# Order of the VectorE steady-state loop around the block-product evacuation and the final combine

A Trainium2 kernel in raw Bass, reviewed for correctness before it was run.

## The reference

~~~python
import numpy as np
import jax
import jax.numpy as jnp
def _softmax(x, axis=-1):
    return jax.nn.softmax(x, axis=axis)
def _gelu(x):
    return jax.nn.gelu(x, approximate=True)
def _silu(x):
    return jax.nn.silu(x)
def _sigmoid(x):
    return jax.nn.sigmoid(x)
def _layernorm(x, axis=-1, eps=1e-05):
    m = jnp.mean(x, axis=axis, keepdims=True)
    v = jnp.var(x, axis=axis, keepdims=True)
    return (x - m) / jnp.sqrt(v + eps)
def _scatter_add(tgt, idx, src, axis=0):
    return tgt.at[idx].add(src)
def _segment_sum(src, seg, n):
    return jax.ops.segment_sum(src, seg, n)
kernel_name = 'mk_xattn_ffn_d1_seqx_r4_ac5f2b'
def setup_inputs(seed: int=0):
    np.random.seed(seed)
    _w = jnp.asarray
    def _rec_inputs():
        import jax
        import jax.numpy as jnp
        _rk = jax.random.key(seed)
        x = -0.0002928 + 1 * jax.random.normal(jax.random.fold_in(_rk, 1), (128, 128, 256), jnp.float32)
        _lenS = 128 - jax.random.randint(jax.random.fold_in(_rk, 7), (128,), 0, max(1, 128 // 4) + 1, jnp.int32)
        _lenS2 = 128 - jax.random.randint(jax.random.fold_in(_rk, 8), (128,), 0, max(1, 128 // 4) + 1, jnp.int32)
        _ctx_1024P = jax.random.normal(jax.random.fold_in(_rk, 11), (128, 16, 256), jnp.float32)
        _ctx_1024c = jax.random.dirichlet(jax.random.fold_in(_rk, 511), 0.3 * jnp.ones((16,), jnp.float32), (128, 128))
        _ctx_1024t = jnp.einsum('bsk,bkd->bsd', _ctx_1024c, _ctx_1024P)
        _ctx_1024t = _ctx_1024t * jax.lax.rsqrt(jnp.mean(jnp.square(_ctx_1024t)) + 1e-12) * 0.953939
        ctx_1024 = -1.39393e-06 + 0.999914 * (_ctx_1024t + 0.3 * jax.random.normal(jax.random.fold_in(_rk, 611), (128, 128, 256), jnp.float32))
        return (x, ctx_1024)
    x, ctx_1024 = _rec_inputs()
    def _L0_xattn_setup():
        import jax, jax.numpy as jnp
        import numpy as np
        import math
        B, T, E, H = (2, 512, 256, 16)
        D = E // H
        key = jax.random.key(seed)
        ks = jax.random.split(key, 8)
        s = 1.0 / math.sqrt(E)
        return {'input': jax.random.normal(ks[0], (B, T, E), jnp.float32), 'encoded_features': jax.random.normal(ks[1], (B, T, E), jnp.float32), 'Wq': jax.random.normal(ks[2], (E, E), jnp.float32) * s, 'bq': jnp.zeros((E,), jnp.float32), 'Wkv': jax.random.normal(ks[3], (E, 2 * E), jnp.float32) * s, 'bkv': jnp.zeros((2 * E,), jnp.float32), 'Wo': jax.random.normal(ks[4], (E, E), jnp.float32) * s, 'bo': jnp.zeros((E,), jnp.float32)}
    _L0_xattn_all = _L0_xattn_setup()
    _L0_xattn_in = {k: v for k, v in _L0_xattn_all.items() if k in ('Wq', 'bq', 'Wkv', 'bkv', 'Wo', 'bo')}
    del _L0_xattn_all
    def _L0_ffn_setup():
        import jax, jax.numpy as jnp
        import numpy as np
        CAPACITY_RATIO = 0.75
        key = jax.random.key(seed)
        k1, k2, k3 = jax.random.split(key, 3)
        B, L, D = (4, 2048, 256)
        x = jax.random.normal(k1, (B, L, D), dtype=jnp.float32)
        w_router = jax.random.normal(k2, (D,), dtype=jnp.float32) * 0.02
        w_block = jax.random.normal(k3, (D, D), dtype=jnp.float32) * 0.02
        return {'x': x, 'w_router': w_router, 'w_block': w_block}
    _L0_ffn_all = _L0_ffn_setup()
    _L0_ffn_in = {k: v for k, v in _L0_ffn_all.items() if k in ('w_router', 'w_block')}
    del _L0_ffn_all
    return {'x': x, 'ctx_1024': ctx_1024, 'L0_xattn_Wq': _L0_xattn_in['Wq'], 'L0_xattn_bq': _L0_xattn_in['bq'], 'L0_xattn_Wkv': _L0_xattn_in['Wkv'], 'L0_xattn_bkv': _L0_xattn_in['bkv'], 'L0_xattn_Wo': _L0_xattn_in['Wo'], 'L0_xattn_bo': _L0_xattn_in['bo'], 'L0_ffn_w_router': _L0_ffn_in['w_router'], 'L0_ffn_w_block': _L0_ffn_in['w_block']}
def reference(x, ctx_1024, L0_xattn_Wq, L0_xattn_bq, L0_xattn_Wkv, L0_xattn_bkv, L0_xattn_Wo, L0_xattn_bo, L0_ffn_w_router, L0_ffn_w_block):
    import jax
    import jax.numpy as jnp
    def _L0_xattn_ref(input, encoded_features, Wq, bq, Wkv, bkv, Wo, bo):
        import jax, jax.numpy as jnp
        import numpy as np
        import math
        B, T, E, H = (2, 512, 256, 16)
        D = E // H
        b, tq, _ = input.shape
        tk = encoded_features.shape[1]
        q = (input @ Wq + bq).reshape(b, tq, H, D).transpose(0, 2, 1, 3)
        kv = (encoded_features @ Wkv + bkv).reshape(b, tk, 2, H, D).transpose(2, 0, 3, 1, 4)
        k, v = (kv[0], kv[1])
        scores = jnp.einsum('bhqd,bhkd->bhqk', q, k) / math.sqrt(D)
        attn = jax.nn.softmax(scores, axis=2)
        out = jnp.einsum('bhqk,bhkd->bhqd', attn, v)
        out = out.transpose(0, 2, 1, 3).reshape(b, tq, H * D)
        return out @ Wo + bo
    def _L0_ffn_ref(x, w_router, w_block):
        import jax, jax.numpy as jnp
        import numpy as np
        CAPACITY_RATIO = 0.75
        B, L, D = x.shape
        k = max(1, int(L * CAPACITY_RATIO))
        scores = jnp.einsum('bld,d->bl', x, w_router)
        _, top_idx = jax.lax.top_k(scores, k)
        selected = jnp.take_along_axis(x, top_idx[:, :, None], axis=1)
        processed = jax.nn.gelu(jnp.einsum('bkd,de->bke', selected, w_block))
        batch_idx = jnp.arange(B)[:, None]
        out = x.at[batch_idx, top_idx].set(processed)
        return out
    x = x + _L0_xattn_ref(_layernorm(x, axis=-1), ctx_1024, L0_xattn_Wq, L0_xattn_bq, L0_xattn_Wkv, L0_xattn_bkv, L0_xattn_Wo, L0_xattn_bo)
    x = x + _L0_ffn_ref(_layernorm(x, axis=-1), L0_ffn_w_router, L0_ffn_w_block)
    return x
_drawn_inputs = setup_inputs
def setup_inputs(seed=0):
    import zlib
    import numpy as np
    out = dict(_drawn_inputs(seed))
    spreads = {'L0_xattn_bq': (0.0, 0.1), 'L0_xattn_bkv': (0.0, 0.1), 'L0_xattn_bo': (0.0, 0.1)}
    factors = {}
    for name, (base, spread) in spreads.items():
        noise = np.random.default_rng([zlib.crc32(name.encode()), seed]).standard_normal(out[name].shape)
        drawn = base * np.exp(spread * noise) if base else spread * noise
        out[name] = jnp.asarray(drawn.astype(out[name].dtype))
    for name, factor in factors.items():
        out[name] = (out[name] * factor).astype(out[name].dtype)
    return out
~~~

## The kernel before

This version passed the check below.

Parts that the change does not touch are left out, as marked.

~~~python
import math
from contextlib import ExitStack
import concourse.bass as bass
from concourse import mybir
def cross_attention_routed_ffn(
    nc: bass.Bass,
    x: bass.AP,
    ctx_in: bass.AP,
    w_q: bass.AP,
    b_q: bass.AP,
    w_kv: bass.AP,
    b_kv: bass.AP,
    w_o: bass.AP,
    b_o: bass.AP,
    w_router: bass.AP,
    w_block: bass.AP,
    out: bass.AP,
):
    f32 = mybir.dt.float32
    f32r = mybir.dt.float32r
    ALU = mybir.AluOpType
    ACT = mybir.ActivationFunctionType
    AX = mybir.AxisListType
    B, T, E = x.shape
    H = 16
    D = E // H
    P = 128
    C = E // P
    J = 4
    KEEP = int(T * 0.75)
    DROP = T - KEEP
    EPS = 1e-5
    LOWEST = -3.4028234663852886e38
    SCALE = 1.0 / D ** 0.5
    assert T == P and E == C * P and B % 16 == 0 and DROP % 8 == 0
    GROUP = 8
    R = 16
    CUBIC = 0.044715
    SLOPE = (2.0 / math.pi) ** 0.5
    ZW = E + 2
    ctx = ExitStack()
    with ctx:
        def sb(name, shape, dt=f32):
            return ctx.enter_context(nc.sbuf_tensor(name, shape, dt))
        def sem(name):
            return ctx.enter_context(nc.semaphore(name))
# ... lines 47 to 107 left out
        ps_s = ctx.enter_context(nc.psum_tensor("ps_s", [P, J + 1, C, 2, T], f32))
        ps_t = ctx.enter_context(nc.psum_tensor("ps_t", [P, 512], f32))
        ps_a = ctx.enter_context(nc.psum_tensor("ps_a", [P, 512], f32))
        ps_q = ctx.enter_context(nc.psum_tensor("ps_q", [P, 512], f32))
# ... lines 112 to 192 left out
        U_ON_ACT = tuple(range(B - 13, B - 8)) + tuple(range(B - 5, B))
        SQUARE_ON_ACT, GELU_ON_DVE = B - 5, B - 7
# ... lines 195 to 253 left out
        def _(pe):
# ... lines 255 to 450 left out
            for s in range(2, B - 1):
                sure = 20 <= s < B - 8
                if s >= 4:
                    transpose_inputs(s + 5, True)
# ... lines 455 to 457 left out
                values(s - 1)
                queries_or_keys(s + 2, 1, sure)
                queries_or_keys(s + 3, 0, sure)
                keep_columns(s - 16)
                candidates(s - 12)
                projection(s - 2, sure)
                pair_ready(s + 1, sure)
                inputs_ready(s + 6)
                block_product(s - 4, sure)
                if sure:
                    scaled_values_ready(s - 1)
                transpose_x1(s - 3, sure)
                router_bank_free(s + 1)
                attention(s - 1, sure)
            scores(B - 1)
            values(B - 2)
# ... lines 474 to 492 left out
        def _(act):
# ... lines 494 to 584 left out
            for s in range(2, B):
                sure = 20 <= s < B - 1
                x1_high(s - 4, sure)
                exps(s - 1, 0, halves=(0,))
                attention_copy(s - 2, sure)
                exps(s - 1, 0, halves=(1,))
                gelu_tanh(s - 7)
                inputs_high(s + 5, sure)
                exps(s, 3, sure)
                exps(s, 2)
                exps(s, 1)
# ... lines 596 to 624 left out
        def _(dve):
# ... lines 626 to 654 left out
                dve.wait_ge(w_z_hi_ready, 1)
                nc.vector.tensor_tensor(w_z_lo[:, :, :], w_z_sb[:, :, :], w_z_hi[:, :, :].bitcast(f32),
                                        ALU.subtract).then_inc(w_z_lo_ready, 1)
            def x1_low(b):
                if has(b):
                    dve.wait_ge(xt_hi_ready, upto(b))
                    nc.vector.tensor_tensor(xt_lo[:, b % 2, :], ps_xt, xt_hi[:, b % 2, :].bitcast(f32),
                                            ALU.subtract).then_inc(xt_ready, 1)
            def residual(b, settled=False):
                if has(b):
                    dve.wait_ge(o_mm, upto(b))
                    if not settled:
                        dve.wait_ge(xb_ready, upto(b))
                    nc.vector.tensor_tensor(x1_sb[:, b % R, :], ps_proj, x_sb[:, b % R, :],
                                            ALU.add).then_inc(x1_ready, 1)
            def stats2_of_pair(b):
                if b % 2 == 0 and has(b):
                    dve.wait_ge(x1_ready, upto(b + 1))
                    nc.vector.bn_stats(st2[:, pair(b), :],
                                       x1_sb[:, b % R:b % R + 2, :].rearrange("p q e -> p e q")).then_inc(st2_ready, 2)
            def stats2_of_one(b):
                dve.wait_ge(x1_ready, upto(b))
                nc.vector.bn_stats(st2_one[:, b % 2, :], x1_sb[:, b % R, :]).then_inc(st2_one_ready, 1)
            def aggregate2_of_one(b):
                dve.wait_ge(st2_one_ready, b - (B - 2) + 1)
                nc.vector.bn_aggr(mean_var_one[:, b % R, :], st2_one[:, b % 2, :]).then_inc(mean_var_one_ready, 1)
            def stats1_of_pair(b):
                if b % 2 == 0 and has(b):
                    dve.wait_ge(x_in[pair(b)], landed(b))
                    nc.vector.bn_stats(st1[:, pair(b), :],
                                       x_sb[:, b % R:b % R + 2, :].rearrange("p q e -> p e q")).then_inc(st1_ready, 2)
            def inverse_sums_23(b):
                if has(b):
                    dve.wait_ge(exp_ready[2], upto(b))
                    nc.vector.reciprocal(recip[:, b % 4, :].rearrange("p (c j q) -> p j c q", c=C, j=J)[:, 2:4, :, :],
                                         ps_s[:, 2:4, :, :, 0]).then_inc(recip_23_ready, 1)
            def inverse_sums_01(b):
                if has(b):
                    dve.wait_ge(exp_ready[0], upto(b))
                    nc.vector.reciprocal(recip[:, b % 4, :].rearrange("p (c j q) -> p c j q", c=C, j=J)[:, :, 0:2, :],
                                         sums[:, b % 4, :, :, :]).then_inc(recip_ready, 1)
            def inputs_low(b):
                if has(b):
                    n, h = (b // 2) % 4, b % 2
                    dve.wait_ge(t_hi_ready, upto(b))
                    part = (slice(None), n, slice(None), slice(None), slice(h * T, (h + 1) * T))
                    nc.vector.tensor_tensor(t_lo[part].rearrange("p k c t -> p (k c) t"),
                                            inputs_bank(b)[:, :].rearrange("p (n t) -> p n t", t=T),
                                            t_hi[part].rearrange("p k c t -> p (k c) t").bitcast(f32),
                                            ALU.subtract).then_inc(t_lo_ready, 1)
            def queries(b, settled=False):
                if b % 2 == 0 and has(b):
                    dve.wait_ge(q_mm, upto(b + 1))
                    if has(b - 6) and not settled:
                        dve.wait_ge(q_eo_in[(b // 2) % 2], stripes(b - 4))
                    if b == 2:
                        dve.wait_ge(bq_scaled, 1)
                    nc.vector.tensor_tensor(q_raw[:, (b // 2) % 2, :, :, :].rearrange("p c b t -> p c (b t)"),
                                            ps_q[:, :].rearrange("p (c t) -> p c t", c=C),
                                            bq_sb[:, :].rearrange("p (c a) -> p c a", a=1).to_broadcast([P, C, 2 * T]),
                                            ALU.add).then_inc(q_raw_ready, 2)
            def keys(b, settled=False):
                if b % 2 == 0 and has(b):
                    dve.wait_ge(k_mm, upto(b + 1))
                    if has(b - 4) and not settled:
                        dve.wait_ge(s_mm[J - 1], upto(b - 3))
                    if b == 0:
                        dve.wait_ge(qk_bias_in, 32)
                    nc.vector.tensor_tensor(k_sb[:, (b // 2) % 2, :, :],
                                            keys_bank(b)[:, :].rearrange("p (c t) -> p c t", c=C),
                                            bk_sb[:, :].rearrange("p (c a) -> p c a", a=1).to_broadcast([P, C, 2 * T]),
                                            ALU.add).then_inc(k_ready, 2)
            def values_and_bias(b, settled=False):
                if has(b):
                    dve.wait_ge(v_mm, upto(b))
                    if b == 0:
                        dve.wait_ge(vo_bias_in, 32)
                    if has(b - 2) and not settled:
                        dve.wait_ge(v_pad_ready, upto(b - 2))
                    nc.vector.tensor_tensor(v_sb[:, b % 2, :], ps_v, bv_sb[:, :], ALU.add).then_inc(v_ready, 1)
            def product_scaled(b, settled=False):
                if has(b):
                    dve.wait_ge(z_mm, upto(b))
                    if not settled:
                        dve.wait_ge(rstd2_ready, upto(b))
                    if b % 2 == 0 and has(b - R):
                        dve.wait_ge(stored[pair(b)], landed(b - R))
                    if b == 0:
                        dve.wait_ge(w_lo_ready["v"], 1)
                    nc.vector.tensor_scalar(z_sb[:, b % R, :], ps_z, rstd2[:, b % R:b % R + 1], None,
                                            ALU.mult).then_inc(z_ready, 1)
            def gelu_product(b):
                dve.wait_ge(tanh_ready, upto(b))
                nc.vector.scalar_tensor_tensor(z_sb[:, b % R, 0:E], g_sb[:, b % 4, :], 1.0, z_sb[:, b % R, 0:E],
                                               ALU.add, ALU.mult).then_inc(gelu_dve_ready, 1)
            def router(b, step):
                if b % GROUP or not has(b):
                    return
                if step == 0:
                    dve.wait_ge(score_mm, upto(b + 7))
                    nc.vector.tensor_scalar(cand[:, :], ps_cand[:, ::-1], -1.0, None, ALU.mult).then_inc(cand_ready, 8)
                elif step <= 8:
                    rnd, replace = divmod(step - 1, 2)
                    if replace:
                        dve.wait_ge(top_found, b + 2 * rnd + 2)
                        nc.vector.match_replace(cand[:, :], top8[:, :], cand[:, :], LOWEST).then_inc(top_dropped, 2)
                    else:
                        if rnd == 0:
                            dve.wait_ge(cand_ready, b + 8)
                        else:
                            dve.wait_ge(top_dropped, b + 2 * rnd)
                        nc.vector.max(top8[:, :], cand[:, :]).then_inc(top_found, 2)
                elif step == 9:
                    dve.wait_ge(top_dropped, b + 8)
                    if has(b - 1):
                        dve.wait_ge(keep_mm, b)
                    nc.vector.tensor_scalar(keep_row[0:GROUP, ::-1], cand[:, :], LOWEST, None, ALU.is_gt).then_inc(keep_row_ready, 8)
                elif step == 10:
                    dve.wait_ge(keep_mm, b + 8)
                    dve.wait_ge(rstd2_ready, b + 8)
                    g, r = (b // GROUP) % 2, b % R
                    nc.vector.scalar_tensor_tensor(drop_rstd[:, g, :], ps_keep[:, 0:GROUP], -1.0, rstd2[:, r:r + GROUP], ALU.add, ALU.mult)
                    nc.vector.tensor_scalar(half_keep[:, g, :], ps_keep[:, 0:GROUP], 0.5, None, ALU.mult).then_inc(keep_col_ready, 8)
            def final(b, settled=False):
                if has(b):
                    if b in U_ON_ACT:
                        dve.wait_ge(u_act_ready, u_on_act(b))
                    else:
                        dve.wait_ge(u_ready, b + 1 - u_on_act(b))
                    if settled:
                        pass
                    elif b < GELU_ON_DVE:
                        dve.wait_ge(gelu_ready, upto(b))
                    else:
                        dve.wait_ge(gelu_dve_ready, b - GELU_ON_DVE + 1)
                    k, r = b % GROUP, b % R
                    nc.vector.scalar_tensor_tensor(z_sb[:, r, 0:E], z_sb[:, r, 0:E], half_keep[:, (b // GROUP) % 2, k:k + 1],
                                                   x1_sb[:, r, :], ALU.mult, ALU.add).then_inc(final_ready, 1)
            even_odd_mask()
            stats1_of_pair(0)
            weights_low("q")
            stats1_of_pair(2)
            weights_low("k")
            inputs_low(0)
            inputs_low(1)
            query_bias()
            stats1_of_pair(4)
            inputs_low(2)
            nc.vector.memset(v_pad[:, :, :, :, :], 0.0).then_inc(v_pad_zero, 1)
            keys(0)
            inputs_low(3)
            for j in (3, 2, 1, 0):
                maxima(0, j)
            queries(2)
            weights_low("v")
            inputs_low(4)
            inverse_sums_23(0)
            keys(2)
            stats1_of_pair(6)
            maxima(1, 3)
            maxima(1, 2)
            centre_block_weights()
            inverse_sums_01(0)
            maxima(1, 1)
            inputs_low(5)
            values_and_bias(0)
            maxima(1, 0)
            inputs_low(6)
            inverse_sums_23(1)
            stats1_of_pair(8)
            queries(4)
            for s in range(2, B):
                sure = 20 <= s < B - 1
                x1_low(s - 4)
                if s == 3:
                    block_weights_low()
                router(s - 13, 2)
                router(s - 14, 4)
                router(s - 15, 6)
                router(s - 16, 8)
                maxima(s, 3)
                maxima(s, 2)
                router(s - 16, 9)
                values_and_bias(s - 1, sure)
                inputs_low(s + 5)
                inverse_sums_01(s - 1)
                maxima(s, 1)
                queries(s + 3, sure)
                router(s - 16, 10)
                router(s - 12, 0)
                keys(s + 2, sure)
                residual(s - 2, sure)
                maxima(s, 0)
                if s == B - 1:
                    values_and_bias(B - 1)
                router(s - 12, 1)
                router(s - 13, 3)
                router(s - 14, 5)
                router(s - 15, 7)
                inverse_sums_23(s)
                final(s - 16, sure)
                product_scaled(s - 4, sure)
                stats2_of_pair(s - 3)
                if s >= 4:
                    stats1_of_pair(s + 10)
                if s < 4:
                    stats1_of_pair(2 * s + 6)
            router(B - 16, 8)
            x1_low(B - 4)
            router(B - 16, 9)
            inverse_sums_01(B - 1)
            router(B - 16, 10)
            x1_low(B - 3)
            product_scaled(B - 4)
            gelu_product(B - 7)
            residual(B - 2)
            stats2_of_one(B - 2)
            aggregate2_of_one(B - 2)
            final(B - 16)
            final(B - 15)
            x1_low(B - 2)
            gelu_product(B - 6)
            residual(B - 1)
            stats2_of_one(B - 1)
            aggregate2_of_one(B - 1)
            product_scaled(B - 3)
            x1_low(B - 1)
            final(B - 14)
            gelu_product(B - 5)
            product_scaled(B - 2)
            final(B - 13)
            final(B - 12)
            gelu_product(B - 4)
            product_scaled(B - 1)
            final(B - 11)
            for step in range(9):
                router(B - 8, step)
            router(B - 8, 9)
            gelu_product(B - 3)
            router(B - 8, 10)
            gelu_product(B - 2)
            gelu_product(B - 1)
            final(B - 10)
            final(B - 9)
            for b in range(B - 8, B):
                final(b)
        @block.gpsimd
        def _(pool):
            nc.gpsimd.memset(ident[:, :], 0.0).then_inc(mask_step, 1)
            nc.gpsimd.memset(keep_row[:, :], 0.0).then_inc(mask_step, 1)
            nc.gpsimd.memset(minus_half[:, :], -0.5).then_inc(mask_step, 1)
            nc.gpsimd.memset(w_z_sb[:, :, E + 1:E + 2], 0.0).then_inc(mask_step, 1)
            nc.gpsimd.memset(minus_mean[:, :], -1.0 / E).then_inc(mask_step, 1)
            pool.wait_ge(mask_step, 5)
            nc.gpsimd.affine_select(out=ident[:, :], in_=ident[:, :], compare_op=ALU.not_equal, fill=1.0, base=0,
                                    pattern=[[-1, P]], channel_multiplier=1).then_inc(const_ready, 1)
            nc.gpsimd.memset(q_eo[:, 1, :, :, :, :], 0.0).then_inc(q_eo_zero, 1)
            def rstd1_of_pair(b):
                if b % 2 == 0 and has(b):
                    r = slice(b % R, b % R + 2)
                    pool.wait_ge(st1_ready, upto(b + 1))
                    nc.gpsimd.tensor_scalar(ve1[:, r], m2_1[:, r], 1.0 / E, EPS, ALU.mult, ALU.add).then_inc(ve1_ready, 2)
                    nc.gpsimd.tensor_scalar(neg_m1[:, r], mean1[:, r], -1.0, None, ALU.mult)
                    pool.wait_ge(ve1_ready, upto(b + 1))
                    nc.gpsimd.tensor_tensor(rstd1[:, r], ve1[:, r], minus_half[:, :], ALU.pow).then_inc(rstd1_ready, 2)
            def normalise(b, settled=False):
                if has(b):
                    r = b % R
                    pool.wait_ge(rstd1_ready, upto(b))
                    if has(b - 4) and not settled:
                        pool.wait_ge(t_mm, upto(b - 4))
                    nc.gpsimd.tensor_scalar(xhat[:, b % 4, :], x_sb[:, r, :], neg_m1[:, r:r + 1], rstd1[:, r:r + 1],
                                            ALU.add, ALU.mult).then_inc(xhat_ready, 1)
            def input_and_bias(b):
                if has(b):
                    pool.wait_ge(xhat_ready, upto(b))
                    if b == 0:
                        pool.wait_ge(vo_bias_in, 32)
                    nc.gpsimd.tensor_tensor(x_sb[:, b % R, :], x_sb[:, b % R, :], bo_sb[:, :],
                                            ALU.add).then_inc(xb_ready, 1)
            def values_over_sums(b, settled=False):
                if has(b):
                    pool.wait_ge(recip_ready, upto(b))
                    if not settled:
                        pool.wait_ge(v_ready, upto(b))
                    if has(b - 2) and not settled:
                        pool.wait_ge(a_mm, upto(b - 2))
                    nc.gpsimd.tensor_tensor(v_pad[:, b % 2, :, 0:3:2, :],
                                            v_sb[:, b % 2, :].rearrange("p (g q d) -> p g q d", q=2, d=D),
                                            recip[:, b % 4, :].rearrange("p (g q a) -> p g q a", q=2, a=1)
                                            .to_broadcast([P, H // 2, 2, D]),
                                            ALU.mult).then_inc(v_pad_ready, 1)
            def rstd2_of_pair(b):
                if b % 2 == 0 and has(b):
                    r = slice(b % R, b % R + 2)
                    pool.wait_ge(st2_ready, upto(b + 1))
                    nc.gpsimd.tensor_scalar(ve2[:, r], m2_2[:, r], 1.0 / E, EPS, ALU.mult, ALU.add).then_inc(ve2_ready, 2)
                    pool.wait_ge(ve2_ready, upto(b + 1))
                    nc.gpsimd.tensor_tensor(rstd2[:, r], ve2[:, r], minus_half[:, :], ALU.pow).then_inc(rstd2_ready, 2)
            def rstd2_of_one(b):
                pool.wait_ge(mean_var_one_ready, b - (B - 2) + 1)
                nc.gpsimd.tensor_scalar(ve2[:, b % R:b % R + 1], m2_2[:, b % R:b % R + 1], 1.0, EPS,
                                        ALU.mult, ALU.add).then_inc(ve2_ready, 1)
                pool.wait_ge(ve2_ready, upto(b))
                nc.gpsimd.tensor_tensor(rstd2[:, b % R:b % R + 1], ve2[:, b % R:b % R + 1], minus_half[:, 0:1],
                                        ALU.pow).then_inc(rstd2_ready, 1)
            def gelu_square(b, settled=False):
                if has(b):
                    pool.wait_ge(z_ready, upto(b))
                    if has(b - 4) and not settled:
                        pool.wait_ge(gelu_ready, upto(b - 4))
                    nc.gpsimd.tensor_tensor(g_sb[:, b % 4, :], z_sb[:, b % R, 0:E], z_sb[:, b % R, 0:E],
                                            ALU.mult).then_inc(square_ready, 1)
            def gelu_factor(b):
                if has(b):
                    if b < SQUARE_ON_ACT:
                        pool.wait_ge(square_ready, upto(b))
                    else:
                        pool.wait_ge(square_act_ready, b - SQUARE_ON_ACT + 1)
                    nc.gpsimd.tensor_scalar(g_sb[:, b % 4, :], g_sb[:, b % 4, :], CUBIC, 1.0,
                                            ALU.mult, ALU.add).then_inc(factor_ready, 1)
            def gelu_cubic(b):
                if has(b):
                    pool.wait_ge(factor_ready, upto(b))
                    nc.gpsimd.tensor_tensor(g_sb[:, b % 4, :], g_sb[:, b % 4, :], z_sb[:, b % R, 0:E],
                                            ALU.mult).then_inc(cubic_ready, 1)
            def gelu_sum(b):
                if has(b):
                    pool.wait_ge(tanh_ready, upto(b))
                    nc.gpsimd.tensor_scalar(g_sb[:, b % 4, :], g_sb[:, b % 4, :], 1.0, 1.0,
                                            ALU.add, ALU.mult).then_inc(gelu_sum_ready, 1)
            def gelu_product(b):
                if has(b):
                    pool.wait_ge(gelu_sum_ready, upto(b))
                    nc.gpsimd.tensor_tensor(z_sb[:, b % R, 0:E], g_sb[:, b % 4, :], z_sb[:, b % R, 0:E],
                                            ALU.mult).then_inc(gelu_ready, 1)
            def scale_and_shift(b):
                if b % GROUP == 0 and has(b):
                    g, r = (b // GROUP) % 2, b % R
                    pool.wait_ge(keep_col_ready, upto(b + 7))
                    nc.gpsimd.tensor_tensor(beta[:, g, :], drop_rstd[:, g, :], mean2[:, r:r + GROUP], ALU.mult)
                    nc.gpsimd.tensor_scalar(alpha[:, g, :], drop_rstd[:, g, :], -1.0, 1.0, ALU.mult, ALU.add).then_inc(beta_ready, 8)
            def unprocessed(b, settled=False):
                if has(b):
                    g, k, r = (b // GROUP) % 2, b % GROUP, b % R
                    pool.wait_ge(beta_ready, upto(b))
                    if not settled:
                        pool.wait_ge(xt_mm, upto(b))
                    nc.gpsimd.tensor_scalar(x1_sb[:, r, :], x1_sb[:, r, :], alpha[:, g, k:k + 1], beta[:, g, k:k + 1],
                                            ALU.mult, ALU.add).then_inc(u_ready, 1)
            rstd1_of_pair(0)
            normalise(0)
            normalise(1)
            rstd1_of_pair(2)
            normalise(2)
            normalise(3)
            rstd1_of_pair(4)
            normalise(4)
            normalise(5)
            input_and_bias(0)
            input_and_bias(1)
            rstd1_of_pair(6)
            normalise(6)
            normalise(7)
            input_and_bias(2)
            input_and_bias(3)
            pool.wait_ge(v_pad_zero, 1)
            values_over_sums(0)
            rstd1_of_pair(8)
            for s in range(2, 4):
                values_over_sums(s - 1)
                normalise(s + 6)
                input_and_bias(2 * s)
                input_and_bias(2 * s + 1)
                rstd1_of_pair(2 * s + 6)
            normalise(10)
            for s in range(4, B):
                sure = 20 <= s < B - 1
                normalise(s + 7, sure)
                rstd1_of_pair(s + 9)
                rstd2_of_pair(s - 4)
                gelu_square(s - 5, sure)
                values_over_sums(s - 1, sure)
                scale_and_shift(s - 16)
                unprocessed(s - 16, sure)
                gelu_factor(s - 5)
                gelu_sum(s - 7)
                input_and_bias(s + 4)
                gelu_cubic(s - 5)
                gelu_product(s - 7)
            rstd2_of_pair(B - 4)
            gelu_factor(B - 5)
            scale_and_shift(B - 16)
            values_over_sums(B - 1)
            gelu_cubic(B - 5)
            unprocessed(B - 16)
            unprocessed(B - 15)
            rstd2_of_one(B - 2)
            gelu_factor(B - 4)
            gelu_cubic(B - 4)
            unprocessed(B - 14)
            rstd2_of_one(B - 1)
# ... lines 1057 to 1065 left out
_INS = ["x", "ctx_1024", "L0_xattn_Wq", "L0_xattn_bq", "L0_xattn_Wkv", "L0_xattn_bkv", "L0_xattn_Wo", "L0_xattn_bo",
        "L0_ffn_w_router", "L0_ffn_w_block"]
def kernel(**inputs):
# ... lines 1069 to 1074 left out
    for name in _INS:
        a = _np.ascontiguousarray(inputs[name])
        arrays[f"in_{name}"] = a
        args.append(nc.dram_tensor(f"in_{name}", a.shape, _mybir.dt.from_np(a.dtype), kind="ExternalInput").ap())
    shape = inputs["x"].shape
    args.append(nc.dram_tensor("out", shape, _mybir.dt.float32, kind="ExternalOutput").ap())
# ... lines 1081 to 1084 left out
~~~

## The change

The VectorE program handles 128 samples in a software pipeline. Late in each trip it evacuates the routed-FFN product of sample `s - 4` from PSUM, scaled by `rstd2`, and combines the finished sample `s - 16` for storing. The change issues the evacuation ahead of the combine. `ps_z` is then released and `z_ready` raised one instruction earlier, so TensorE and the GELU chain on GpSimd can move on while the combine runs.

~~~diff
--- before.py
+++ after.py
@@ -851,10 +851,10 @@
                 router(s - 13, 3)
                 router(s - 14, 5)
                 router(s - 15, 7)
                 inverse_sums_23(s)
+                product_scaled(s - 4, sure)
                 final(s - 16, sure)
-                product_scaled(s - 4, sure)
                 stats2_of_pair(s - 3)
                 if s >= 4:
                     stats1_of_pair(s + 10)
                 if s < 4:
~~~

## The check

The check is the build for the chip, then a run in the instruction-level simulator with its race detector on. The run must end, and the outputs must be finite and agree with the reference within bounds. The ways it can end:

A. it passes
B. a data race: two accesses to the same memory (SBUF, PSUM or DRAM) that nothing orders, a PSUM bank conflict among them
C. a semaphore race: a wait that different increments can meet, or an increment or clear that is not ordered with a wait and can change what the wait sees
D. deadlock or hang: instructions wait on each other for ever, whether the build finds the cycle, the simulator stops, or the run times out
E. NaN or inf turns up in an output or on the way
F. wrong values: finite, but they differ from the reference by more than the check allows
G. a read of memory that was never written or still holds another tile's data, or an access out of bounds
H. the build refuses the kernel: no space, an operand or instruction that the hardware rules do not allow, or a check of the builder such as low-precision accumulation
I. the chip stops the program with an error

## The review, before the run

Only the order of two VectorE calls changes, so the question is which orderings followed from the old position.

**Tiles and rings.** `product_scaled(s - 4)` writes `z_sb` slot `(s-4)%16`. `final(s - 16)` touches `z_sb` and `x1_sb` slot `s%16`. The slots differ, so the two calls share no data.

Reuse of the `z_sb` slot is still guarded by `dve.wait_ge(stored[pair(b)], landed(b - R))` on even `b`. That store covers samples `s-20` and `s-19`, whose finals ran by trip `s-3`. Safe.

**PSUM.** `ps_z` is read after `dve.wait_ge(z_mm, upto(b))`. Reading it earlier only releases the bank earlier. Safe.

**Consumers of `z_ready`.** It no longer implies that `final(s - 16)` is done. The next writers of that slot are VectorE's `residual(s)` and `product_scaled(s)`: the former waits for `o_mm`, which TensorE raises after waiting for a VectorE increment later than `final(s - 16)`, and the latter waits for the store, which follows `final`. Safe in the visible code.

**Deadlock.** `product_scaled(s - 4)` needs TensorE's `block_product(s - 4)` and, when unsettled, GpSimd's `rstd2_of_pair(s - 4)`. That needs `st2_ready` from VectorE trip `s-1`. Neither needs `final(s - 16)`. No cycle, and increment counts are unchanged.

**`rstd2`, the doubtful place.** `product_scaled` reads `rstd2[:, b % R:b % R + 1]`, which GpSimd writes in `rstd2_of_pair`. The explicit guard is `if not settled: dve.wait_ge(rstd2_ready, upto(b))`. With `sure = 20 <= s < B - 1`, it is skipped for `s` = 20 to 126, so another wait must imply it.

In the old order that wait was in `final(s - 16, sure)`: `dve.wait_ge(u_ready, b + 1 - u_on_act(b))`. GpSimd trip `s` issues `rstd2_of_pair(s - 4)` and, later, `unprocessed(s - 16, sure)`, which raises `u_ready`. Seeing `u_ready` at `s-15` therefore covered `rstd2` for `s-4`. In the new order that wait comes after the read.

- **Odd `s`:** the pair is `(s-5, s-4)`, computed in GpSimd trip `s-1`. `final(s - 17)` in VectorE trip `s-1` waited for the end of that work. Still ordered.
- **Even `s`:** the pair is `(s-4, s-3)`, computed in GpSimd trip `s` itself. At `s = 20`, `product_scaled(16, True)` reads `rstd2[:, 0:1]`, while `rstd2_of_pair(16)` writes `rstd2[:, 0:2]` in trip 20. VectorE's latest direct evidence is `u_ready >= 4` from `final(3)`, which is GpSimd trip 19.

Other routes to GpSimd trip 20, tried in turn:
- `z_mm`: `block_product(s - 4, sure)` is issued before `scaled_values_ready(s - 1)`, so it does not carry `values_over_sums(s - 1)` of GpSimd trip `s`.
- `o_mm` for `s-2`: this goes through `attention(s - 2)` and `v_pad_ready` of GpSimd trip `s-1`.
- `exp_ready[2]` for `s`: ScalarE first passes `gelu_tanh(s-7)`, fed by `gelu_cubic` of GpSimd trip `s-2`, and `attention_copy(s-2)`, which reaches GpSimd trip `s-1`.
- `t_hi_ready` for `s+5`: this uses `normalise(s+5)` from GpSimd trip `s-2`.
- `router(s - 16, 10)` waits `rstd2_ready` only to `b + 8 = s-8`, and only on group boundaries.
- `stored` for `s-20`: this depends on trips up to `s-3`.

None reaches it. Nothing orders the GpSimd write before the VectorE read on even trips 20 to 126. Even if the write usually lands first, a happens-before detector reports the pair. If it lands late, sample 16 is scaled with sample 0's `rstd2`, which is finite and wrong. Slot 0 was already written for sample 0, so this is not an uninitialised read.

**Numerics, shapes, dtypes.** Unchanged. Trips before 20 and the last trip keep the explicit wait.

Least trust: `product_scaled(s - 4, sure)` ahead of `final(s - 16, sure)`. The remaining doubt is an implied order inside the omitted TensorE or ScalarE helpers.

A 7%, B 87%, C 1%, D 1%, E 0.5%, F 2%, G 1%, H 0.3%, I 0.2%.

Forecast: B.

## The result

The version failed with a data race.

~~~text
RaceCondition: Single-core race (core 0)
READ(rstd2) without proper synchronization with prior op WRITE(rstd2) which is Pool instruction #223, but this READ is only synchronized with Pool instructions through #215.
Prior Instruction I-18451 :  PL TensorTensor out=[dt.float32@rstd2_set:[[16, 128], [1, 2]]] in=[dt.float32@ve2_set:[[16, 128], [1, 2]], dt.float32@minus_half_set:[[2, 128], [1, 2]]] op=AluOpType.pow  update:S[rstd2_r]+=2
Current Instruction I-14452 : DVE TensorScalarPtr wait:S[stored0]>=16 out=[dt.float32@z_sb_set:[[4128, 128], [1, 258]]] in=[dt.float32@ps_t_set:[[512, 128], [1, 258]], dt.float32@rstd2_set:[[16, 128], [1, 1]]] op0=AluOpType.mult reverse0=False op1=AluOpType.bypass reverse1=False apply_transpose=False is_tensor_scalar_addr=False is_scalar_tensor_tensor=False is_tensor_tensor_scan=False negate_second_output=False  update:S[z_ready]++1
~~~

## The repair

A later version passed the same check. Against the failing version:

~~~diff
--- before.py
+++ after.py
@@ -846,19 +846,19 @@
                 residual(s - 2, sure)
                 maxima(s, 0)
                 if s == B - 1:
                     values_and_bias(B - 1)
                 router(s - 12, 1)
                 router(s - 13, 3)
                 router(s - 14, 5)
                 router(s - 15, 7)
                 inverse_sums_23(s)
-                product_scaled(s - 4, sure)
+                product_scaled(s - 4)
                 final(s - 16, sure)
                 stats2_of_pair(s - 3)
                 if s >= 4:
                     stats1_of_pair(s + 10)
                 if s < 4:
                     stats1_of_pair(2 * s + 6)
             router(B - 16, 8)
             x1_low(B - 4)
             router(B - 16, 9)
~~~

## Why

The fault is the new place of `product_scaled(s - 4, sure)`, ahead of `final(s - 16, sure)`, combined with the argument `sure`. Inside `product_scaled`, the guard on the per-partition scale is:

`if not settled: dve.wait_ge(rstd2_ready, upto(b))`

With `sure = 20 <= s < B - 1` and B = 128, that guard is skipped for `s` = 20 to 126. The read of `rstd2` then rests on an order carried by some other wait.

Before the change that other wait was in `final`: `dve.wait_ge(u_ready, b + 1 - u_on_act(b))`. The Pool (GpSimd) loop issues `rstd2_of_pair(s - 4)` and later, in the same trip, `unprocessed(s - 16, sure)`, which raises `u_ready`. In trip 20, `final(4)` needs `u_ready` at 5, which comes after `rstd2_of_pair(16)`. The swap puts the read before that wait.

The message can be placed. The reader carries `wait:S[stored0]>=16`, a wait issued only for even `b` with `has(b - R)`. Its lowest threshold on the first pair slot fits `b` = 16, hence `s` = 20, which is also the first settled trip. The writer is the two-column `pow` of `rstd2_of_pair(16)`.

The distance of 8 between #215 and #223 can be counted in the Pool code, taking engine instructions only. After `unprocessed(3)` in trip 19 come:

1. `gelu_factor(14)`
2. `gelu_sum(12)`
3. `input_and_bias(23)`
4. `gelu_cubic(14)`
5. `gelu_product(12)`
6. `normalise(27)` of trip 20
7. the `ve2` instruction of `rstd2_of_pair(16)`
8. its `pow`

So #215 is `unprocessed(3)`, which `final(3)` waited for in VectorE trip 19, and #223 is the `pow`. A count of the printed Pool instructions from the start gives 210 and 218, the same offset of five for both. The source of that offset is not shown.

By the same count `unprocessed(4)` is #226, so the old order was synchronized past #223. The message also shows that no wait inside the omitted TensorE or ScalarE helpers carried VectorE beyond #215 before this read.

Only even trips are exposed. On an odd `s`, the pair `(s-5, s-4)` was computed in Pool trip `s-1`, before the `unprocessed(s - 17)` that VectorE had already waited for.

The repair is one line: `product_scaled(s - 4, sure)` becomes `product_scaled(s - 4)`. `settled` is then False on every trip, so `dve.wait_ge(rstd2_ready, upto(b))` is issued for every sample, and `rstd2_ready` is raised by the `pow` itself. This is a cure: the wait is on the very write being read, and it does not depend on where `final` stands. The call stays in its new place, ahead of `final`. The repaired version passed the same check, so the added wait closes no cycle.

On odd trips the restored wait is redundant for ordering. Putting the two calls back in their old order would also serve, as the version before the change passed. The evidence does not settle whether the faulty version would have computed wrong values, because the detector stopped the run first. It also gives no timing for either order.

## On a chip

It could do harm on a chip: the Trainium skill's "Trainium Architecture — The Big Picture" says engines synchronize only through semaphores and calls unsynchronized access to the same memory a real hazard. If VectorE came first, sample 16 would be scaled with sample 0's `rstd2`, as the code reuses slot 0 after `R` = 16 samples, giving a finite wrong result. How often VectorE would win is not shown. The write stands early in its Pool trip and the read late in its VectorE trip.

## The review in hindsight

The review was right in letter, place and first failing trip. The deciding step was to treat the guard skipped by `settled` as a promise that another wait must keep, and then to find which wait kept it: "Seeing `u_ready` at `s-15` therefore covered `rstd2` for `s-4`. In the new order that wait comes after the read."

It then separated even from odd trips by the pairwise producer and put VectorE's newest evidence at "`u_ready >= 4` from `final(3)`, which is GpSimd trip 19". By count, the tool's #215 is `unprocessed(3)`, the instruction that wait needs.

It also tried the indirect routes before concluding, and said that omitted helpers could still hold an order; the message shows that they did not. Its statement that on odd trips `final(s - 17)` waited for the end of the pair's work also holds: the wait is on `unprocessed(s - 17)`, which comes after the `pow` in the same Pool trip.

## What to carry to other kernels

When a wait is skipped in steady state because another wait implies it, the position of that other wait is part of the proof. Before moving a call that takes such a flag, list each skipped wait, find the wait that covers it, and check that it still comes first. Test each parity of the trip when a producer works on pairs: here odd trips stayed ordered and even trips did not. Where the cover is lost, restore the explicit wait on the producer's own semaphore, as the passing repair did.
